# A change to a kernel

A Trainium2 kernel in Tile for eight cores. Each change is traced through the code before it is run; then its result is given, and at the end why.

## The inputs

From the reference program:

~~~python
kernel_name = 'mk_recurrent_d1_jaxref_r8_ba447c'
~~~

The reference program's inputs, by name, type and shape, before any split over the cores:

~~~text
L0_attn_x: bfloat16 [4, 1024, 128]
L0_attn_w_qkv: bfloat16 [128, 384]
L0_attn_b_qkv: bfloat16 [384]
L0_attn_w_out: bfloat16 [128, 128]
L0_attn_b_out: bfloat16 [128]
L0_ffn_gate_w: bfloat16 [16, 128]
L0_ffn_gate_bias: bfloat16 [16]
L0_ffn_Wg: bfloat16 [16, 64, 128]
L0_ffn_Wu: bfloat16 [16, 64, 128]
L0_ffn_Wd: bfloat16 [16, 128, 64]
L0_ffn_Ws_g: bfloat16 [128, 128]
L0_ffn_Ws_u: bfloat16 [128, 128]
L0_ffn_Ws_d: bfloat16 [128, 128]
~~~

## The kernel

This version passes the check below.

~~~python
from concourse import mybir, bass
BF = mybir.dt.bfloat16
F = mybir.dt.float32
I32 = mybir.dt.int32
AF = mybir.ActivationFunctionType
OP = mybir.AluOpType
AX = mybir.AxisListType
E = mybir.EngineType
NEG = -1.0e30
SCALE = 8 ** -0.5
BOUND = 60.0
def input_shard_spec():
    return {"L0_attn_x": (("core_a", "core_b"), None, None)}
def kernel(tc, ins, outs):
    nc = tc.nc
    with (
        tc.sbuf_pool(name="sb", bufs=1) as sb,
        tc.sbuf_pool(name="wk", bufs=3) as wk,
        tc.psum_pool(name="ps", bufs=1) as ps,
    ):
        with tc.manual_schedule():
            build(tc, nc, ins, outs[0], sb, wk, ps)
def build(tc, nc, ins, out, sb, wk, ps):
    V, S, G, T = nc.vector, nc.scalar, nc.gpsimd, nc.tensor
    def U(name, dt=F):
        return ps.tile([128, 2, 512 if dt is F else 1024], dt, name=name, tag="u", bufs=2)
    def P1(name, shape=(128, 512), dt=F):
        return ps.tile(list(shape), dt, name=name, tag="s", bufs=3)
    def mm(o, l, r, st, sp=True):
        return T.matmul(o, lhsT=l, rhs=r, start=st, stop=sp, skip_group_check=True)
    x = ins["L0_attn_x"]
    xs = sb.tile([128, 8, 128], BF, name="xs")
    xv = x[0].rearrange("(s p) d -> p s d", p=128)
    nc.sync.dma_start(out=xs[:, 0:2, :], in_=xv[:, 0:2, :])
    nc.scalar.dma_start(out=xs[:, 2:5, :], in_=xv[:, 2:5, :])
    nc.sync.dma_start(out=xs[:, 5:8, :], in_=xv[:, 5:8, :])
    S.preload_act_table_set("natural_log_exp_and_others")
    wqkv = sb.tile([128, 384], BF, name="wqkv")
    nc.scalar.dma_start(out=wqkv[:], in_=ins["L0_attn_w_qkv"][:, :])
    brow = sb.tile([1, 384], BF, name="brow")
    nc.sync.dma_start(out=brow[:], in_=ins["L0_attn_b_qkv"].rearrange("(o n) -> o n", o=1))
    gw = sb.tile([16, 128], BF, name="gw")
    nc.scalar.dma_start(out=gw[:], in_=ins["L0_ffn_gate_w"][:, :])
    wd = sb.tile([128, 16, 64], BF, name="wd")
    nc.sync.dma_start(out=wd[:], in_=ins["L0_ffn_Wd"].rearrange("e h i -> h e i"))
    wuN = sb.tile([128, 1, 1024], BF, name="wuN")
    nc.sync.dma_start_transpose(out=wuN[:], in_=ins["L0_ffn_Wu"].rearrange("e i h -> (e i) h"))
    wsT = [sb.tile([128, 1, 128], BF, name=f"wsT{i}") for i in range(3)]
    for i, k in ((1, "L0_ffn_Ws_u"), (0, "L0_ffn_Ws_g"), (2, "L0_ffn_Ws_d")):
        nc.sync.dma_start_transpose(out=wsT[i][:], in_=ins[k][:, :])
    wgN = sb.tile([128, 1, 1024], BF, name="wgN")
    nc.sync.dma_start_transpose(out=wgN[:], in_=ins["L0_ffn_Wg"].rearrange("e i h -> (e i) h"))
    gb = sb.tile([128, 16], BF, name="gb")
    nc.sync.dma_start(out=gb[:], in_=ins["L0_ffn_gate_bias"].rearrange("(o n) -> o n", o=1).to_broadcast([128, 16]))
    wo = sb.tile([128, 128], BF, name="wo")
    nc.sync.dma_start(out=wo[0:96, :], in_=ins["L0_attn_w_out"][32:128, :])
    nc.sync.dma_start(out=wo[96:128, :], in_=ins["L0_attn_w_out"][0:32, :])
    bo = sb.tile([1, 128], BF, name="bo")
    nc.sync.dma_start(out=bo[:], in_=ins["L0_attn_b_out"].rearrange("(o n) -> o n", o=1))
    par_sp = nc.sync.snap(nc.sync.partition_id() % 2)
    xo = sb.tile([128, 2, 256], BF, name="xo")
    for jp in range(2):
        for jj in range(2):
            nc.sync.dma_start(out=xo[64 * jj : 64 * jj + 64, jp, :].rearrange("t (e d) -> t e d", e=2),
                              in_=x[0, bass.ds(par_sp * 128 + 512 * jp + 256 * jj, 128)].rearrange("(t e) d -> t e d", e=2))
    fill = sb.tile([128, 512], BF, name="fill")
    V.memset(fill[:], 0.0)
    ones = sb.tile([1, 128], BF, name="ones")
    V.memset(ones[:], 1.0)
    qG = sb.tile([128, 4, 512], BF, name="qG")
    for a in range(4):
        V.memset(qG[:, a, :], 0.0)
    eps = sb.tile([128, 1], F, name="eps")
    V.memset(eps[:], 1e-5)
    par_v = nc.vector.snap(nc.vector.partition_id() % 2)
    vG = sb.tile([128, 8, 4, 9], BF, name="vG")
    V.memset(vG[:, :, :, 8:9], 1.0)
    vL = sb.tile([128, 8, 4, 25], BF, name="vL")
    V.memset(vL[:, :, :, 24:25], 1.0)
    gs8 = sb.tile([128, 4, 8], F, name="gs8")
    V.memset(gs8[:], NEG)
    idn = sb.tile([128, 128], BF, name="idn")
    G.memset(idn[:], 0.0)
    G.affine_select(out=idn[:], in_=idn[:], compare_op=OP.not_equal, fill=1.0, base=0, pattern=[[-1, 128]], channel_multiplier=1)
    xnT = sb.tile([128, 9 * 128], BF, name="xnT")
    G.memset(xnT[:, 0:128], 0.0)
    prow = sb.tile([1, 2, 4, 32], BF, name="prow")
    G.memset(prow[:], 0.0)
    c2 = sb.tile([1, 2], BF, name="c2")
    G.memset(c2[:, 0:1], NEG)
    G.memset(c2[:, 1:2], 0.0)
    for t, row in ((1, 27), (0, 9)):
        V.tensor_copy(prow[:, t, :, row : row + 1], c2[:, bass.ds(par_v, 1)].unsqueeze(1).to_broadcast([1, 4, 1]))
    wqk = sb.tile([128, 4, 4, 32], BF, name="wqk")
    G.memset(wqk[:], 0.0)
    bqk = sb.tile([1, 4, 4, 32], BF, name="bqk")
    G.memset(bqk[:], 0.0)
    G.memset(bqk[:, 0, :, 9:10], 1.0)
    G.memset(bqk[:, 1, :, 8:9], 1.0)
    G.memset(bqk[:, 2, :, 27:28], 1.0)
    G.memset(bqk[:, 3, :, 24:27], 1.0)
    wq, wk_, wv_ = wqkv[:, 0:128], wqkv[:, 128:256], wqkv[:, 256:384]
    bq, bk, bv = brow[:, 0:128], brow[:, 128:256], brow[:, 256:384]
    rm4 = sb.tile([128, 3, 4], F, name="rm4")
    G.memset(rm4[:], 1.0)
    G.affine_select(out=rm4[:], in_=rm4[:], compare_op=OP.is_ge, fill=0.0, base=0, pattern=[[-8, 3], [-32, 4]], channel_multiplier=1)
    G.affine_select(out=rm4[:], in_=rm4[:], compare_op=OP.is_ge, fill=0.0, base=7, pattern=[[8, 3], [32, 4]], channel_multiplier=-1)
    G.affine_select(out=rm4[:], in_=rm4[:], compare_op=OP.not_equal, fill=1.0, base=-24, pattern=[[-1, 3], [-32, 4]], channel_multiplier=1)
    G.affine_select(out=rm4[:], in_=rm4[:], compare_op=OP.not_equal, fill=1.0, base=-27, pattern=[[0, 3], [-32, 4]], channel_multiplier=1)
    rmask = sb.tile([128, 3], F, name="rmask")
    for i, src in ((1, wk_), (0, wq)):
        G.tensor_copy(wqk[:, 2 + i, :, 0:24], src[:, 32:128].rearrange("p (a d) -> p a d", a=4))
        G.tensor_copy(wqk[:, i, :, 0:8], src[:, 0:32].rearrange("p (a d) -> p a d", a=4))
    for i, src in ((0, bq), (1, bk)):
        G.tensor_copy(bqk[:, i, :, 0:8], src[:, 0:32].rearrange("p (a d) -> p a d", a=4))
        G.tensor_copy(bqk[:, 2 + i, :, 0:24], src[:, 32:128].rearrange("p (a d) -> p a d", a=4))
    w4 = wqk[:].rearrange("p t a c -> p t (a c)")
    b4 = bqk[:].rearrange("p t a c -> p t (a c)")
    pr = prow[:].rearrange("p t a c -> p t (a c)")
    maskL = sb.tile([128, 32], BF, name="maskL")
    G.memset(maskL[:], 3.0e38)
    for h in range(2):
        sl = maskL[64 * h : 64 * h + 64, :]
        G.affine_select(out=sl, in_=sl, compare_op=OP.is_ge, fill=0.0, base=0, pattern=[[-1, 32]], channel_multiplier=1)
        G.affine_select(out=sl, in_=sl, compare_op=OP.is_ge, fill=0.0, base=32, pattern=[[1, 32]], channel_multiplier=-1)
    hblk = sb.tile([128, 16], F, name="hblk")
    G.memset(hblk[:], 1.0)
    G.affine_select(out=hblk[:], in_=hblk[:], compare_op=OP.is_ge, fill=0.0, base=0, pattern=[[-8, 16]], channel_multiplier=1)
    G.affine_select(out=hblk[:], in_=hblk[:], compare_op=OP.is_ge, fill=0.0, base=7, pattern=[[8, 16]], channel_multiplier=-1)
    maskD = sb.tile([128, 128], BF, name="maskD")
    G.memset(maskD[:], 0.0)
    G.affine_select(out=maskD[:], in_=maskD[:], compare_op=OP.is_ge, fill=NEG, base=0, pattern=[[1, 128]], channel_multiplier=-1)
    r3 = sb.tile([96, 3], F, name="r3")
    G.memset(r3[:], 1.0)
    G.affine_select(out=r3[:], in_=r3[:], compare_op=OP.is_ge, fill=0.0, base=0, pattern=[[-32, 3]], channel_multiplier=1)
    G.affine_select(out=r3[:], in_=r3[:], compare_op=OP.is_ge, fill=0.0, base=31, pattern=[[32, 3]], channel_multiplier=-1)
    i3 = sb.tile([96, 32], BF, name="i3")
    G.tensor_tensor(i3[:], idn[0:96, 0:32], idn[0:96, 32:64], OP.add)
    G.tensor_tensor(i3[:], i3[:], idn[0:96, 64:96], OP.add)
    pg = ps.tile([128, 512], F, name="pg", tag="w", bufs=1)
    mm(pg[:], fill[:, 0:128], fill[:], True, False)
    def warm(n, cols=368):
        for i in range(n):
            mm(pg[:, 144 : 144 + cols], fill[:, 0:128], fill[:, 0:cols], False)
    warm(75, 70)
    bst = sb.tile([128, 8, 6], F, name="bst")
    mv = sb.tile([128, 8, 2], F, name="mv")
    lnv = sb.tile([128, 8], F, name="lnv")
    rstd = sb.tile([128, 8], F, name="rstd")
    nmr = sb.tile([128, 8], F, name="nmr")
    xn = sb.tile([128, 8, 128], BF, name="xn")
    tp = [P1(f"tp{h}", (128, 544), BF) for h in range(2)]
    wdT = sb.tile([128, 8, 128], BF, name="wdT")
    wdv = wd[:].rearrange("h e i -> h (e i)").rearrange("h (p r) -> h r p", r=8)
    wgv = wgN[:, 0, :].rearrange("d (p r) -> d r p", r=8)
    wuv = wuN[:, 0, :].rearrange("d (p r) -> d r p", r=8)
    def wgT(r):
        return wgv[:, r, :] if r < 8 else wsT[0][:, 0, :]
    def wuT(r):
        return wuv[:, r, :] if r < 8 else wsT[1][:, 0, :]
    def wdTr(r):
        return wdT[:, r, :] if r < 8 else wsT[2][:, 0, :]
    gwT = sb.tile([128, 16], BF, name="gwT")
    bcol = sb.tile([128, 8], F, name="bcol")
    bab = sb.tile([128, 2], F, name="bab")
    bvc = sb.tile([128, 1], BF, name="bvc")
    def rs(h):
        r = slice(4 * h, 4 * h + 4)
        S.activation(lnv[:, r], mv[:, r, 1], AF.Ln, bias=eps[:, 0:1])
        S.activation(rstd[:, r], lnv[:, r], AF.Exp, scale=-0.5)
    def nrm_s(lo, hi):
        V.scalar_tensor_tensor(nmr[:, lo:hi], mv[:, lo:hi, 0], -1.0, rstd[:, lo:hi], OP.mult, OP.mult)
        for s in range(lo, hi):
            S.activation(xn[:, s, :], xs[:, s, :], AF.Identity, bias=nmr[:, s : s + 1], scale=rstd[:, s : s + 1])
    def nrm_v(s):
        V.tensor_scalar(xn[:, s, :], xs[:, s, :], mv[:, s, 0:1], rstd[:, s : s + 1], OP.subtract, OP.mult)
    for s in range(4):
        V.bn_stats(bst[:, s, :], xs[:, s, :])
    for s in range(4):
        V.bn_aggr(mv[:, s, :], bst[:, s, :])
    rs(0)
    for s in range(4, 8):
        V.bn_stats(bst[:, s, :], xs[:, s, :])
    for s in range(4, 8):
        V.bn_aggr(mv[:, s, :], bst[:, s, :])
    nrm_s(0, 1)
    rs(1)
    for s in range(1, 4):
        nrm_v(s)
    nrm_s(6, 7)
    T.transpose(tp[1][:, 512:528], gw[:], idn[0:16, 0:16])
    for s in range(4):
        T.transpose(tp[0][:, 128 * s : 128 * s + 128], xn[:, s, :], idn[:])
    nrm_v(4)
    nrm_v(5)
    nrm_v(7)
    V.tensor_copy(xnT[:, bass.ds((1 - par_v) * 128, 512)], tp[0][:, 0:512])
    misc = P1("misc")
    for i, row in enumerate([b4[:, t, :] for t in range(4)] + [bq, bk]):
        mm(misc[:, i : i + 1], row, ones[:, 0:1], i == 0)
    mm(misc[0:96, 6:7], bv[:, 32:128], ones[:, 0:1], False)
    mm(misc[96:128, 6:7], bv[:, 0:32], ones[:, 0:1], False)
    wtp = ps.tile([128, 2, 1024], BF, name="wtp", tag="u", bufs=2)
    for r in range(8):
        T.transpose(wtp[:, 0, 128 * r : 128 * r + 128], wdv[:, r, :], idn[:])
    S.copy(wdT[:].rearrange("p r h -> p (r h)"), wtp[:, 0, :])
    for s in range(4, 8):
        T.transpose(tp[1][:, 128 * (s % 4) : 128 * (s % 4) + 128], xn[:, s, :], idn[:])
    warm(1)
    V.tensor_copy(xnT[:, bass.ds((1 - par_v) * 128 + 512, 512)], tp[1][:, 0:512])
    own = xnT[:, 128 : 128 + 1024].rearrange("p (j two t) -> p j two t", j=4, two=2)[:, :, 0, :]
    V.tensor_copy(bcol[:, 0:7], misc[:, 0:7])
    V.tensor_reduce(rmask[:], rm4[:], AX.X, OP.add)
    V.tensor_copy(gwT[:], tp[1][:, 512:528])
    qT = [sb.tile([128, 512], BF, name=f"qT{t}") for t in range(2)]
    kT = [sb.tile([128, 1024], BF, name=f"kT{t}") for t in range(2)]
    qL = sb.tile([128, 3, 512], BF, name="qL")
    bm = sb.tile([128, 4], F, name="bm")
    bmax = sb.tile([1, 1], F, name="bmax")
    flag = sb.tile([1, 1], I32, name="flag")
    lgv = misc[:, 64:128]
    def kproj(t):
        pk = U("pk")
        for hb in range(2):
            mm(pk[:, hb, :], w4[:, 2 * t + 1, :], xnT[:, 512 * hb : 512 * hb + 512], True, hb == 1)
        mm(pk[:, 0, 0:128], pr[:, t, :], ones[:], False)
        S.activation(kT[t][:], pk[:].rearrange("p b n -> p (b n)"), AF.Identity, bias=bcol[:, 2 * t + 1 : 2 * t + 2])
    def qproj(t):
        pq = P1("pq")
        mm(pq[:], w4[:, 2 * t, :], own, True)
        return pq
    e_ = sb.tile([128, 64], F, name="e_")
    na = sb.tile([128, 64], F, name="na")
    pc = [P1("pc0")]
    mm(pc[0][:], wk_, xnT[:, 0:512], True)
    pq1 = qproj(1)
    pc.append(U("pc1"))
    mm(pc[1][:, 0, :], wk_, xnT[:, 512:1024], True)
    S.activation(qT[1][:], pq1[:], AF.Identity, bias=bcol[:, 2:3])
    xnO = sb.tile([128, 512], BF, name="xnO")
    G.tensor_copy(xnO[:].rearrange("p (j t) -> p j t", j=4), own)
    for r in range(3):
        G.tensor_scalar(qL[:, r, :], qT[1][:], rmask[:, r : r + 1], 0.0, OP.mult, OP.add)
    V.tensor_reduce(bm[:, 0:1], pc[0][:], AX.X, OP.max, apply_absolute_value=True)
    V.tensor_reduce(bm[:, 3:4], pc[1][:, 0, :], AX.X, OP.max, apply_absolute_value=True)
    kproj(1)
    pcq = P1("pcq")
    mm(pcq[:], wq, own, True)
    for j in range(4):
        mm(lgv[:, 16 * j : 16 * j + 16], own[:, j, :], gwT[:], True)
    V.tensor_reduce(bm[:, 1:2], pcq[:], AX.X, OP.max, apply_absolute_value=True)
    V.scalar_tensor_tensor(bab[:], bcol[:, 4:6], -1.0, bcol[:, 4:6], OP.mult, OP.max)
    V.tensor_tensor(bm[:, 0:1], bm[:, 0:1], bm[:, 3:4], OP.max)
    V.tensor_tensor(bm[:, 0:1], bm[:, 0:1], bab[:, 1:2], OP.add)
    V.scalar_tensor_tensor(bm[:, 2:3], bm[:, 1:2], bab[:, 0:1], bm[:, 0:1], OP.add, OP.mult)
    kproj(0)
    mm(misc[0:1, 130:146], bm[:, 2:3], hblk[:], True)
    pq0 = qproj(0)
    V.tensor_copy(bvc[:], bcol[:, 6:7])
    V.tensor_reduce(bmax[:], misc[0:1, 130:146], AX.X, OP.max)
    V.tensor_scalar(flag[:], bmax[:], BOUND / SCALE, None, OP.is_lt)
    S.activation(qT[0][:], pq0[:], AF.Identity, bias=bcol[:, 0:1])
    for a in range(4):
        G.tensor_copy(qG[32 * a : 32 * a + 32, a, :], qT[0][32 * a : 32 * a + 32, :])
    S.activation(na[:], lgv, AF.Abs)
    S.activation(e_[:], na[:], AF.Exp, scale=-1.0)
    sc = sb.tile([128, 64], F, name="sc")
    rc = sb.tile([128, 64], F, name="rc")
    V.scalar_tensor_tensor(sc[:], lgv, 0.0, e_[:], OP.is_ge, OP.max)
    pw = U("pw")
    for g in (1, 0):
        for i in range(4):
            j, cp = (4 * g + i) // 2, i % 2
            for p2 in range(2):
                st = 128 * (2 * j + 1) + 64 * cp + 32 * p2 - 32
                mm(pw[64 * p2 : 64 * p2 + 64, g, 96 * i : 96 * i + 96], xnT[:, st : st + 64], wv_[:, 32:128], True)
    pv = P1("pv")
    for s in range(8):
        mm(pv[:, 32 * s : 32 * s + 32], xnT[:, 128 * s : 128 * s + 128], wv_[:, 0:32], True)
    for g in (1, 0):
        V.tensor_copy(vL[:, 4 * g : 4 * g + 4, :, 0:24].rearrange("p s a d -> p (s a) d"), pw[:, g, 0:384].rearrange("p (x d) -> p x d", d=24))
    S.copy(vG[:, :, :, 0:8].rearrange("p s h d -> p (s h) d"), pv[:, 0:256].rearrange("p (x d) -> p x d", d=8))
    warm(4)
    safe = nc.values_load(flag[0:1, 0:1], engines=(E.PE, E.DVE, E.Activation, E.Pool), min_val=0, max_val=1)
    with tc.If(safe == 0):
        true_max(tc, nc, sb, U, P1, mm, qT, kT, qL, qG, rmask, maskD, idn)
    sel16 = sb.tile([16, 128], BF, name="sel16")
    G.memset(sel16[:], 1.0)
    G.affine_select(out=sel16[:], in_=sel16[:], compare_op=OP.is_ge, fill=0.0, base=0, pattern=[[1, 128]], channel_multiplier=-8)
    G.affine_select(out=sel16[:], in_=sel16[:], compare_op=OP.is_ge, fill=0.0, base=7, pattern=[[-1, 128]], channel_multiplier=8)
    sf = sb.tile([128, 4, 4, 4], F, name="sf")
    hi = sb.tile([128, 16, 2], F, name="hi")
    s2 = sb.tile([128, 16, 2], F, name="s2")
    s1 = sb.tile([128, 4, 4], F, name="s1")
    m8 = sb.tile([128, 4, 8], F, name="m8")
    off = sb.tile([128, 4, 4], F, name="off")
    mk = sb.tile([128, 4, 16], F, name="mk")
    m9 = sb.tile([128, 4, 8], F, name="m9")
    sel = sb.tile([128, 4, 16], F, name="sel")
    ws = sb.tile([128, 4], F, name="ws")
    cw = sb.tile([128, 4, 16], BF, name="cw")
    cwT = sb.tile([16, 512], BF, name="cwT")
    cwb = sb.tile([128, 512], BF, name="cwb")
    up = sb.tile([128, 9, 512], BF, name="up")
    bo2 = sb.tile([1, 128], BF, name="bo2")
    sc4 = sc[:].rearrange("p (j e) -> p j e", j=4)
    sfx = sf[:].rearrange("p j g e -> p (j g) e")
    def route0():
        V.tensor_scalar(rc[:], e_[:], 1.0, None, OP.add)
        V.reciprocal(rc[:], rc[:])
    def route1():
        V.tensor_tensor(sc[:], sc[:], rc[:], OP.mult)
        V.tensor_tensor(sf[:].rearrange("p j g e -> p j (g e)"), sc4, gb[:].unsqueeze(1).to_broadcast([128, 4, 16]), OP.add)
    def route2():
        V.tensor_tensor(hi[:], sfx[:, :, 0:2], sfx[:, :, 2:4], OP.max)
        V.tensor_tensor(s2[:], sfx[:, :, 0:2], sfx[:, :, 2:4], OP.add)
        V.tensor_tensor(s1[:].rearrange("p j g -> p (j g)"), hi[:, :, 0], hi[:, :, 1], OP.add)
        V.tensor_tensor(s2[:, :, 0], s2[:, :, 0], s2[:, :, 1], OP.max)
    def route3():
        V.tensor_tensor(gs8[:, :, 0:4], s1[:], s2[:, :, 0].rearrange("p (j g) -> p j g", j=4), OP.max)
        for j in range(4):
            V.max(m8[:, j, :], gs8[:, j, :])
    def route4():
        V.tensor_tensor(off[:], gs8[:, :, 0:4], m8[:, :, 1:2].to_broadcast([128, 4, 4]), OP.is_lt)
    def route5():
        V.scalar_tensor_tensor(
            mk[:].rearrange("p j (g e) -> p (j g) e", g=4),
            off[:].rearrange("p j g -> p (j g)").unsqueeze(2).to_broadcast([128, 16, 4]),
            NEG, sfx, OP.mult, OP.add)
    def route6():
        for j in range(4):
            V.max(m9[:, j, :], mk[:, j, :])
    def route7():
        V.tensor_tensor(sel[:], mk[:], m9[:, :, 3:4].to_broadcast([128, 4, 16]), OP.is_ge)
    def route8():
        V.tensor_tensor(sel[:], sel[:], sc4, OP.mult)
    def route9():
        V.tensor_reduce(ws[:], sel[:], AX.X, OP.add)
    def route10():
        V.tensor_scalar(ws[:], ws[:], 1e-20, 0.4, OP.add, OP.mult)
    def route11():
        V.reciprocal(ws[:], ws[:])
    def route12():
        V.tensor_tensor(cw[:], sel[:], ws[:].unsqueeze(2).to_broadcast([128, 4, 16]), OP.mult)
    pcwb = [None, None]
    def cwt():
        pcwb[0] = P1("pcw", (128, 1024), BF)
        for j in range(4):
            T.transpose(pcwb[0][0:16, 128 * j : 128 * j + 128], cw[:, j, :], idn[:])
        V.tensor_copy(cwT[:], pcwb[0][0:16, 0:512])
    def cwbc():
        pcb = P1("pcb")
        mm(pcb[:], sel16[:], cwT[:], True)
        V.tensor_copy(cwb[:], pcb[:])
    def upm(r):
        pu = P1("pu")
        mm(pu[:], wuT(r), xnO[:], True)
        if r < 8:
            V.tensor_tensor(up[:, r, :], pu[:], cwb[:], OP.mult)
        else:
            V.tensor_copy(up[:, r, :], pu[:])
    def outbias():
        pbo = P1("pbo")
        mm(pbo[0:1, 0:128], bvc[:], wo[:], True)
        V.tensor_tensor(bo2[:], pbo[0:1, 0:128], bo[:], OP.add)
    ctxT = [sb.tile([128, 256], BF, name=f"ctxT{jp}") for jp in range(2)]
    acc = []
    po = []
    def l_scores(jp, ap):
        u = U("ul")
        for jj in range(2):
            for c in range(4):
                for b in range(2):
                    a = 2 * ap + b
                    q0 = 128 * (2 * jp + jj) + 32 * c
                    k0 = 128 * (2 * (2 * jp + jj) + 1) + 32 * (c - 1)
                    col = 192 * jj + 96 * (c // 2)
                    p0 = 64 * (c % 2)
                    mm(u[p0 : p0 + 64, b, col : col + 96], kT[1][32 * a : 32 * a + 32, k0 : k0 + 64],
                       qL[32 * a : 32 * a + 32, :, q0 : q0 + 32], True)
        return u, 384
    def l_mask(jp, ap, pt):
        v = pt[:, :, 0:384].rearrange("p b (x q) -> p b x q", q=32)
        V.tensor_tensor(v, v, maskL[:].unsqueeze(1).unsqueeze(1).to_broadcast([128, 2, 12, 32]), OP.min)
    def l_out(jp, ap, pt):
        if not acc:
            acc.extend(P1(f"acc{p2}") for p2 in range(2))
        for jj in range(2):
            for b in range(2):
                for c in range(4):
                    a = 2 * ap + b
                    p2, cp = c % 2, c // 2
                    col = 192 * jj + 96 * cp
                    o = 100 * (2 * jj + cp) + 25 * a
                    mm(acc[p2][0:96, o : o + 25], pt[64 * p2 : 64 * p2 + 64, b, col : col + 96],
                       vL[64 * p2 : 64 * p2 + 64, 2 * (2 * jp + jj) + cp, a, :], True)
    cL = [sb.tile([96, 2, 2, 2, 96], BF, name=f"cL{jp}") for jp in range(2)]
    rl = sb.tile([96, 2, 16], F, name="rl")
    rlm = sb.tile([96, 2, 16, 3], F, name="rlm")
    def l_norm(jp):
        av = [acc[p2][0:96, 0:400].rearrange("p (x n) -> p x n", n=25) for p2 in range(2)]
        for p2 in range(2):
            V.reciprocal(rl[:, p2, :], av[p2][:, :, 24])
        V.tensor_tensor(rlm[:].rearrange("p b x r -> p (b x) r"), rl[:].rearrange("p b x -> p (b x)").unsqueeze(2).to_broadcast([96, 32, 3]),
                        r3[:].unsqueeze(1).to_broadcast([96, 32, 3]), OP.mult)
        for p2 in range(2):
            V.tensor_tensor(cL[jp][:, :, :, p2, :].rearrange("p j c (a r d) -> p (j c) a r d", a=4, r=3),
                            acc[p2][0:96, 0:400].rearrange("p (x a n) -> p x a n", a=4, n=25)[:, :, :, 0:24].rearrange("p x a (r d) -> p x a r d", d=8),
                            rlm[:, p2, :, :].rearrange("p (x a) r -> p x a r", a=4).unsqueeze(4).to_broadcast([96, 4, 4, 3, 8]), OP.mult)
    def l_tr(jp):
        ptl = P1("ptl")
        for x in range(8):
            mm(ptl[0:96, 32 * x : 32 * x + 32], cL[jp][:, x // 4, (x // 2) % 2, x % 2, :], i3[:], True)
        V.tensor_copy(ctxT[jp][0:96, :], ptl[0:96, 0:256])
    def g_scores(hp, slots):
        u = U("ug")
        n = 0
        for s in slots:
            w = 512 - 128 * (s // 2)
            for b in range(2):
                mm(u[:, b, n : n + w], kT[0][:, 128 * s : 128 * s + 128], qG[:, 2 * hp + b, 512 - w : 512], True)
            n += w
        return u, n
    def g_mask(hp, slots, pt):
        n = 0
        for s in slots:
            if s % 2:
                v = pt[:, :, n : n + 128]
                G.affine_select(out=v, in_=v, compare_op=OP.is_ge, fill=0.0, base=0, pattern=[[0, 2], [1, 128]], channel_multiplier=-1)
            n += 512 - 128 * (s // 2)
    def g_out(hp, slots, pt):
        n = 0
        for s in slots:
            for b in range(2):
                a = 2 * hp + b
                for j in range(s // 2, 4):
                    c = n + 128 * (j - s // 2)
                    mm(pg[:, 36 * j + 9 * a : 36 * j + 9 * a + 9], pt[:, b, c : c + 128], vG[:, s, a, :], False)
            n += 512 - 128 * (s // 2)
    cG = [sb.tile([128, 2, 32], BF, name=f"cG{jp}") for jp in range(2)]
    rg = sb.tile([128, 2, 8], F, name="rg")
    def g_norm(jp):
        gv = pg[:, 72 * jp : 72 * jp + 72].rearrange("p (h n) -> p h n", n=9)
        V.reciprocal(rg[:, jp, :], gv[:, :, 8])
        V.tensor_tensor(cG[jp][:].rearrange("p j (h d) -> p (j h) d", d=8), gv[:, :, 0:8], rg[:, jp, :].unsqueeze(2).to_broadcast([128, 8, 8]), OP.mult)
    def g_tr(jp):
        ptg = P1("ptg", (128, 1024), BF)
        for jj in range(2):
            T.transpose(ptg[96:128, 128 * jj : 128 * jj + 128], cG[jp][:, jj, :], idn[:], tile_position=(0, 96))
        V.tensor_copy(ctxT[jp][96:128, :], ptg[96:128, 0:256])
    def oproj(jp):
        if not po:
            po.append(P1("po", (128, 2, 2, 128)))
        mm(po[0][:, jp, :, :], ones[:, 0:128], bo2[:].unsqueeze(1).to_broadcast([1, 2, 128]), jp == 0, False)
        for e in range(2):
            mm(po[0][:, jp, e, :], ctxT[jp][:].rearrange("d (t e) -> d e t", e=2)[:, e, :], wo[:], False)
    L = [("l", 1, 0), ("l", 1, 1), ("l", 0, 0), ("l", 0, 1)]
    GU = [("g", hp, sl) for sl in ((0,), (1,), (2,), (3,), (4, 5), (6, 7)) for hp in range(2)]
    units = [L[0], L[1], GU[0], GU[1], L[2], GU[2], GU[3], L[3]] + GU[4:]
    side = {
        0: [route0, route1, route2],
        1: [route3, outbias, route4, route5],
        2: [route6],
        3: [lambda: l_norm(1), route7, route8, route9],
        4: [route10, lambda: l_tr(1), lambda: upm(8), route11, route12],
        5: [cwt],
        6: [cwbc],
        7: [lambda: upm(0)],
        8: [lambda: upm(1)],
        9: [lambda: l_norm(0), lambda: upm(2)],
        10: [lambda: l_tr(0), lambda: upm(3)],
        11: [lambda: upm(4)],
        12: [lambda: upm(5)],
        13: [lambda: g_norm(0), lambda: upm(6)],
        14: [lambda: g_tr(0), lambda: upm(7)],
        15: [lambda: oproj(0)],
    }
    every = [sb.tile([128, 8, 256], BF, name=f"every{h}") for h in range(2)]
    mine = [sb.tile([128, 256], BF, name=f"mine{h}") for h in range(2)]
    with tc.collective(replica_groups=[list(range(8))], shared_outs=[e[:] for e in every], sems=2) as cc:
        sco = {}
        def scores(i):
            if i < len(units):
                t = units[i]
                sco[i] = l_scores(*t[1:]) if t[0] == "l" else g_scores(*t[1:])
        pts = {}
        def outp(i):
            t = units[i]
            (l_out if t[0] == "l" else g_out)(*t[1:], pts[i])
        scores(0)
        scores(1)
        due = {}
        for i in range(len(units)):
            due.setdefault(i + 1, []).append(i)
        for i in range(len(units)):
            u, n = sco[i]
            t = units[i]
            pt = pts[i] = wk.tile([128, 2, 512], BF, name="pt", bufs=4)
            S.activation(pt[:, :, 0:n], u[:, :, 0:n], AF.Exp, scale=SCALE)
            (l_mask if t[0] == "l" else g_mask)(*t[1:], pt)
            scores(i + 2)
            for k in due.get(i, []):
                outp(k)
            for f in side.get(i, []):
                f()
        for k in due.get(len(units), []):
            outp(k)
        act = sb.tile([128, 2, 9, 256], BF, name="act")
        order = [8, 0, 1, 2, 3, 4, 5, 6, 7]
        steps = [(h, r) for h in (0, 1) for r in order]
        hg = {}
        py = {}
        def hgm(k):
            if k >= len(steps):
                return
            h, r = steps[k]
            if k % 4 == 0:
                hg["t"] = U("hg")
            hg[k] = hg["t"][:, (k % 4) // 2, 256 * (k % 2) : 256 * (k % 2) + 256]
            mm(hg[k], wgT(r), xnO[:, 256 * h : 256 * h + 256], True)
        def down(k):
            h, r = steps[k]
            if r == 8:
                py[h] = P1(f"py{h}", (128, 2, 128))
                for e in range(2):
                    mm(py[h][:, e, :], xnO[:, 256 * h : 256 * h + 256].rearrange("d (t e) -> d e t", e=2)[:, e, :], idn[:], e == 0, False)
            av = act[:, h, r, :].rearrange("d (t e) -> d e t", e=2)
            for e in range(2):
                mm(py[h][:, e, :], av[:, e, :], wdTr(r), False, r == 7)
        gt = sb.tile([128, 2, 256], BF, name="gt")
        vo = sb.tile([128, 2, 256], F, name="vo")
        def finish(h):
            S.activation(gt[:, h, :], py[h][:].rearrange("p e d -> p (e d)"), AF.Silu)
            V.tensor_tensor(vo[:, h, :], gt[:, h, :], po[0][:, h, :, :].rearrange("p e d -> p (e d)"), OP.mult)
            V.tensor_tensor(mine[h][:], vo[:, h, :], xo[:, h, :], OP.add)
            cc.remote_dma_broadcast_einops(every[h][:], mine[h][:], remote_sem=cc.sems[h], repeat="R p f -> S p R f")
        g_norm(1)
        for k in range(6):
            hgm(k)
        g_tr(1)
        oproj(1)
        for k, (h, r) in enumerate(steps):
            sg = wk.tile([128, 256], BF, name="sg")
            S.activation(sg[:], hg[k], AF.Silu)
            V.tensor_tensor(act[:, h, r, :], sg[:], up[:, r, 256 * h : 256 * h + 256], OP.mult)
            hgm(k + 6)
            down(k)
            if k == 10:
                finish(0)
        finish(1)
        ov = out.rearrange("b (h jj p t e) d -> h jj p t b (e d)", h=2, jj=2, p=2, e=2)
        for h in (0, 1):
            cc.wait_inc(cc.sems[h], 16, acquire=[every[h][:]])
            ev = every[h][:].rearrange("(jj t) (b p) f -> jj p t b f", jj=2, p=2)
            for jj in range(2):
                for p in range(2):
                    (nc.sync if jj == 0 else nc.scalar).dma_start(out=ov[h, jj, p], in_=ev[jj, p])
def true_max(tc, nc, sb, U, P1, mm, qT, kT, qL, qG, rmask, maskD, idn):
    V, G, T = nc.vector, nc.gpsimd, nc.tensor
    band = sb.tile([128, 160], BF, name="band")
    G.memset(band[:], 0.0)
    G.affine_select(out=band[:], in_=band[:], compare_op=OP.is_ge, fill=NEG, base=0, pattern=[[1, 160]], channel_multiplier=-1)
    G.affine_select(out=band[:], in_=band[:], compare_op=OP.is_ge, fill=NEG, base=32, pattern=[[-1, 160]], channel_multiplier=1)
    selm = sb.tile([16, 2, 4, 32], BF, name="selm")
    G.memset(selm[:], 0.0)
    G.affine_select(out=selm[:, 0, :, 8:9], in_=selm[:, 0, :, 8:9], compare_op=OP.not_equal, fill=1.0, base=0, pattern=[[-1, 4], [0, 1]], channel_multiplier=1)
    G.affine_select(out=selm[:, 1, :, 24:27], in_=selm[:, 1, :, 24:27], compare_op=OP.not_equal, fill=1.0, base=-4, pattern=[[-3, 4], [-1, 3]], channel_multiplier=1)
    kL = sb.tile([128, 3, 1024], BF, name="kL")
    for r in range(3):
        V.tensor_scalar(kL[:, r, :], kT[1][:], rmask[:, r : r + 1], None, OP.mult)
    pt = P1("fpt", (128, 1024), BF)
    fu = [U("fu0"), U("fu1")]
    nm = sb.tile([128, 16], F, name="nm")
    nmb = sb.tile([128, 16], BF, name="nmb")
    mT = sb.tile([16, 512], BF, name="mT")
    for j in range(4):
        ns = 2 * j + 2
        for a in range(4):
            u = fu[a % 2]
            uf = u[:].rearrange("p b n -> p (b n)")
            for lo in range(0, ns, 4):
                hi = min(lo + 4, ns)
                mm(uf[:, 128 * lo : 128 * hi], qT[0][32 * a : 32 * a + 32, 128 * j : 128 * j + 128], kT[0][32 * a : 32 * a + 32, 128 * lo : 128 * hi], True, hi != ns)
            mm(uf[:, 128 * ns - 128 : 128 * ns], maskD[:], idn[:], False)
            V.tensor_reduce(nm[:, a : a + 1], uf[:, 0 : 128 * ns], AX.X, OP.max)
        for a in range(4):
            u = fu[a % 2]
            k0 = 128 * (2 * j + 1) - 32
            mm(u[:, 0, 0:480], idn[:], band[:].unsqueeze(1).to_broadcast([128, 3, 160]), True, False)
            mm(u[:, 0, 0:480], qT[1][32 * a : 32 * a + 32, 128 * j : 128 * j + 128], kL[32 * a : 32 * a + 32, :, k0 : k0 + 160], False)
            V.tensor_reduce(nm[:, 4 + 3 * a : 7 + 3 * a], u[:, 0, 0:480].rearrange("p (r n) -> p r n", r=3), AX.X, OP.max)
        V.tensor_scalar(nmb[:], nm[:], -1.0, None, OP.mult)
        T.transpose(pt[0:16, 0:128], nmb[:], idn[:])
        V.tensor_copy(mT[:, 128 * j : 128 * j + 128], pt[0:16, 0:128])
    for t in range(2):
        mm(fu[t][:, 0, :], selm[:, t, :, :].rearrange("p a c -> p (a c)"), mT[:], True)
        V.tensor_tensor(qT[t][:], qT[t][:], fu[t][:, 0, :], OP.add)
    for r in range(3):
        V.tensor_scalar(qL[:, r, :], qT[1][:], rmask[:, r : r + 1], None, OP.mult)
    for a in range(4):
        V.tensor_copy(qG[32 * a : 32 * a + 32, a, :], qT[0][32 * a : 32 * a + 32, :])
~~~

## The check

Each version is built for the chip and then run in the instruction-level simulator with its race detector on. The run must end, and the outputs must be finite and agree with the reference within bounds. A version can fail by a data race, a semaphore race, a deadlock, NaN or inf, wrong values, a read of memory that it has not written, or a refusal by the build. The simulator fills memory that was never written with NaN and refuses most reads of bytes that still belong to an earlier tile. Tile gives a tile its slot at its first write; tiles of one tag take their slots in the order in which the code first writes them, while other ready work may be reordered; a deadlock over slots is found when the kernel is built.

## Change 1, to the kernel above

~~~diff
--- before.py
+++ after.py
@@ -266,21 +266,16 @@
     S.activation(e_[:], na[:], AF.Exp, scale=-1.0)
     sc = sb.tile([128, 64], F, name="sc")
     rc = sb.tile([128, 64], F, name="rc")
-    V.scalar_tensor_tensor(sc[:], lgv, 0.0, e_[:], OP.is_ge, OP.max)
-    pw = U("pw")
+    pw = {g: P1(f"pw{g}", (128, 384)) for g in (1, 0)}
     for g in (1, 0):
         for i in range(4):
             j, cp = (4 * g + i) // 2, i % 2
             for p2 in range(2):
                 st = 128 * (2 * j + 1) + 64 * cp + 32 * p2 - 32
-                mm(pw[64 * p2 : 64 * p2 + 64, g, 96 * i : 96 * i + 96], xnT[:, st : st + 64], wv_[:, 32:128], True)
-    pv = P1("pv")
+                mm(pw[g][64 * p2 : 64 * p2 + 64, 96 * i : 96 * i + 96], xnT[:, st : st + 64], wv_[:, 32:128], True)
     for s in range(8):
-        mm(pv[:, 32 * s : 32 * s + 32], xnT[:, 128 * s : 128 * s + 128], wv_[:, 0:32], True)
-    for g in (1, 0):
-        V.tensor_copy(vL[:, 4 * g : 4 * g + 4, :, 0:24].rearrange("p s a d -> p (s a) d"), pw[:, g, 0:384].rearrange("p (x d) -> p x d", d=24))
-    S.copy(vG[:, :, :, 0:8].rearrange("p s h d -> p (s h) d"), pv[:, 0:256].rearrange("p (x d) -> p x d", d=8))
-    warm(4)
+        mm(pg[:, 144 + 32 * s : 176 + 32 * s], xnT[:, 128 * s : 128 * s + 128], wv_[:, 0:32], False)
+    S.copy(vG[:, :, :, 0:8].rearrange("p s h d -> p (s h) d"), pg[:, 144:400].rearrange("p (x d) -> p x d", d=8))
     safe = nc.values_load(flag[0:1, 0:1], engines=(E.PE, E.DVE, E.Activation, E.Pool), min_val=0, max_val=1)
     with tc.If(safe == 0):
         true_max(tc, nc, sb, U, P1, mm, qT, kT, qL, qG, rmask, maskD, idn)
@@ -305,7 +300,10 @@
     bo2 = sb.tile([1, 128], BF, name="bo2")
     sc4 = sc[:].rearrange("p (j e) -> p j e", j=4)
     sfx = sf[:].rearrange("p j g e -> p (j g) e")
+    def vcopy(g):
+        V.tensor_copy(vL[:, 4 * g : 4 * g + 4, :, 0:24].rearrange("p s a d -> p (s a) d"), pw[g][:].rearrange("p (x d) -> p x d", d=24))
     def route0():
+        V.scalar_tensor_tensor(sc[:], lgv, 0.0, e_[:], OP.is_ge, OP.max)
         V.tensor_scalar(rc[:], e_[:], 1.0, None, OP.add)
         V.reciprocal(rc[:], rc[:])
     def route1():
@@ -487,8 +485,11 @@
         def outp(i):
             t = units[i]
             (l_out if t[0] == "l" else g_out)(*t[1:], pts[i])
+        vcopy(1)
+        vcopy(0)
         scores(0)
         scores(1)
+        warm(3)
         due = {}
         for i in range(len(units)):
             due.setdefault(i + 1, []).append(i)
~~~

### Trace

1. Hunks in order.
   - Hunk 1a removes the `sc` comparison, which read `lgv` (columns 64:128 of `misc`, tag "s"), from before the `tc.If`.
   - Hunk 1b replaces `pw = U("pw")` (tag "u") with two tiles `P1(f"pw{g}", (128, 384))` of tag "s", bufs=3, and retargets the 16 V-projection matmuls.
   - Hunk 1c drops `pv` (tag "s"). Its eight matmuls now go to `pg[:, 144 + 32 * s : 176 + 32 * s]` with start False, and `S.copy` into `vG` reads `pg[:, 144:400]`.
   - Hunk 1d removes both `vL` copies and `warm(4)` from before the `tc.If`.
   - Hunk 2 defines `vcopy(g)` and puts the `sc` comparison at the head of `route0`.
   - Hunk 3 calls `vcopy(1)`, `vcopy(0)` before `scores(0)`, and `warm(3)` after `scores(1)`.

2. Shapes of the `pw` tiles. For g=1, i=0: j=2, cp=0, p2=0 gives st = 128·5 − 32 = 608. The output is `pw[1][0:64, 0:96]` from `xnT[:, 608:672]` and 96 weight columns. For g=1, i=3, p2=1: j=3, cp=1, st = 896+64+32−32 = 960, so the output is `pw[1][64:128, 288:384]` from columns 960:1024. For g=0, i=0, p2=0: st = 96. Columns 0:384 are written on both 64-partition halves, and `vcopy` reads exactly those 384 as 16×24. The destination `vL[:, 4g:4g+4, :, 0:24]` is also 16×24. Each tile is 384·4 = 1536 bytes, inside one 2 KiB bank. Each matmul has start True and none accumulates, so clearing bits elsewhere in the bank costs nothing. Shapes and values agree.

3. Is `pg` a sound target without a start flag? The Trainium skill's PSUM page says that a matmul without `first_mm` adds where the bit is set and overwrites where it is clear. `mm(pg[:], fill[:, 0:128], fill[:], True, False)` writes all 512 columns with products of `V.memset(fill[:], 0.0)`, setting every bit. `warm(75, 70)` touches columns 144:214 and `warm(1)` touches 144:512, all adding zero. For s=0 the output is columns 144:176, for s=3 it is 240:272, for s=7 it is 368:400. Each is written once, onto zero, so the sum equals the old `pv`. The copy's view of 144:400 is 32×8, the same as `pv[:, 0:256]`.

4. Does the V data in `pg` disturb the global attention sums? `g_out` writes at `36 * j + 9 * a`; its largest end is 36·3 + 9·3 + 9 = 144. The V data begins at 144. `g_norm` reads 72·jp to 72·jp+72, at most 144. `warm(3)` adds zeros to 144:512 after the `vG` copy in code, and nothing reads those columns later. The same-bank accesses of TensorE and ScalarE to one tensor are tracked by Tile. This place holds no error.

5. The moved comparison: `sc` is written in `route0` and first read in `route1` (`sc[:], sc[:], rc[:]`), both in `side[0]` in that order. `e_` is not rewritten before then. As values this is fine. As a lifetime it stretches `misc`: its last reader is now in `side[0]`, which runs at i=0 of the unit loop, after the `tc.If`.

6. How are the three slots of tag "s" filled up to that point? First writes, in code order:
   - tp1 (the `gw` transpose), tp0, misc: three slots.
   - pc0 and pq1 follow the releases of tp0 and tp1, after their copies to `xnT` and `gwT`.
   - pcq follows pc0, released by the `bm` reduction. pq0 follows pq1, released by the `qT[1]` activation.
   - pw1 follows pcq, released by `V.tensor_reduce(bm[:, 1:2], pcq[:], ...)`. pw0 follows pq0, released by the `qT[0]` activation.

   So up to pw0 nothing blocks. The holders are then misc, pw1 and pw0.

7. Who needs a tag "s" slot next? After `values_load` comes `with tc.If(safe == 0): true_max(...)`. Inside it, `pt = P1("fpt", (128, 1024), BF)` takes tag "s", bufs=3. Its first write is `T.transpose(pt[0:16, 0:128], nmb[:], idn[:])`, at j=0. It is the fourth tile wanted while three are held. Which holder can be released before it?
   - pw1: last reader `vcopy(1)`, placed after the `tc.If`, inside the collective block.
   - pw0: last reader `vcopy(0)`, likewise after.
   - misc: last reader the `sc` comparison in `route0`, after both.

   None has its last reader before the conditional. In the old code the `sc` comparison, the `vL` copies and the `vG` copy all stood ahead of it, so misc and pv were finished and `pw` lay in tag "u".

8. Can the later readers move ahead of the conditional and free a slot? `vcopy(1)` depends only on `pw1` and `vL`, so as data it is ready. But the whole build runs in `with tc.manual_schedule()`, and the readers are written after the block. An `If` is scheduled as one discrete unit, and its inside cannot interleave with instructions outside. VectorE is a strict FIFO: `true_max` issues the next j's `V.tensor_reduce` and `V.tensor_copy(mT..., pt...)` before `vcopy`. Hence the transpose into `fpt` waits for a release by a VectorE instruction queued behind the conditional, while VectorE waits inside it for that transpose. This is a cycle. Hoisting across the conditional would break it, and no printed line does that.

9. Does the flag being 1 at run time help? `values_load` gives a run-time value, and both paths must have slots assigned when the kernel is built. Skipping the branch in the simulator does not remove the slot request of `fpt` from the build.

10. Tag "u" after the change: fu0 and fu1 need two slots. Their predecessors are the two `pk` tiles, each released by its `kT` activation before the conditional. The later `ul` tiles follow `fu`'s last adds. No block arises there.

11. Remaining places. `vcopy` is a VectorE copy from one PSUM tile into SBUF, which is legal. `S.copy` from PSUM is legal. After the conditional, pbo and acc would follow the releases in order. The closure names `pw`, `lgv` and `e_` are bound in `build` before use.

12. Weighing. The arithmetic of the change is sound: the riskiest-looking value path, V into `pg`, closes on the zero `fill` matmul. The slot count does not close: misc, pw1 and pw0 hold all three slots of tag "s" across the conditional, whose `fpt` needs a fourth, and their only last readers lie beyond it. The forecast is a deadlock over slots found at build; the small remaining chance is that the scheduler lifts `vcopy` above the block.

Verdict before the run: it deadlocks (chance of passing: 6 in 100).

### Result

The version deadlocked.

~~~text
concourse.bass_interp.DeadlockException: Deadlock detected!
Tile fpt_499 (needed by I-478, BassTileConditionalBlock from kernel.py::280) is waiting for a slot of tag 's' of pool 'ps' (bufs=3); all of that tag's slots are held by misc_350, pw0_439, pw1_438.
If the tiles on a line above must be live at the same time, raise bufs= for their tag or give some of them another tag.
Core 0, ins I-633, InstMemset from kernel.py::283 deadlocked waiting for instruction I-478, BassTileConditionalBlock from kernel.py::280 to start in instruction I-633
Core 0, ins I-634, InstTensorScalarAffineSelect from kernel.py::284 deadlocked waiting for instruction I-633, InstMemset from kernel.py::283 to complete in instruction I-634
Core 0, ins I-635, InstTensorScalarAffineSelect from kernel.py::285 deadlocked waiting for instruction I-634, InstTensorScalarAffineSelect from kernel.py::284 to complete in instruction I-635
Core 0, ins I-665, InstRemoteDMABroadcastHostgenTriggerAnt from kernel.py::478 deadlocked waiting for instruction I-635, InstTensorScalarAffineSelect from kernel.py::285 to start in instruction I-665
Core 0, ins I-666, InstRegisterAlu from kernel.py::478 deadlocked waiting for instruction I-665, InstRemoteDMABroadcastHostgenTriggerAnt from kernel.py::478 to start in instruction I-666
Core 0, ins I-667, InstTensorCopy from kernel.py::304 deadlocked waiting for instruction I-478, BassTileConditionalBlock from kernel.py::280 to start in instruction I-667
Core 0, ins I-668, InstTensorCopy from kernel.py::304 deadlocked waiting for instruction I-667, InstTensorCopy from kernel.py::304 to start in instruction I-668
Core 0, ins I-670, InstMatmult from kernel.py::30 deadlocked waiting for instruction I-625, InstTensorScalarPtr from kernel.py::600 to complete in instruction I-670
Core 0, ins I-670, InstMatmult from kernel.py::30 deadlocked waiting for instruction I-626, InstTensorScalarPtr from kernel.py::600 to complete in instruction I-670
Core 0, ins I-670,
~~~

## Trying a fix

Step 7 found this fault: the message has fpt_499, needed by conditional block I-478, waiting on tag 's' (bufs=3) while misc_350, pw0_439 and pw1_438 hold its slots. A repair can release one holder ahead of the block; the `sc` comparison, last reader of `misc`, suffices and leaves both deferred `vL` copies.

~~~diff
--- before.py
+++ after.py
@@ -267,4 +267,5 @@
     sc = sb.tile([128, 64], F, name="sc")
     rc = sb.tile([128, 64], F, name="rc")
+    V.scalar_tensor_tensor(sc[:], lgv, 0.0, e_[:], OP.is_ge, OP.max)
     pw = {g: P1(f"pw{g}", (128, 384)) for g in (1, 0)}
     for g in (1, 0):
@@ -304,5 +305,4 @@
         V.tensor_copy(vL[:, 4 * g : 4 * g + 4, :, 0:24].rearrange("p s a d -> p (s a) d"), pw[g][:].rearrange("p (x d) -> p x d", d=24))
     def route0():
-        V.scalar_tensor_tensor(sc[:], lgv, 0.0, e_[:], OP.is_ge, OP.max)
         V.tensor_scalar(rc[:], e_[:], 1.0, None, OP.add)
         V.reciprocal(rc[:], rc[:])
~~~

With the comparison ahead of the `tc.If`, `misc` has no later reader, so only pw1 and pw0 cross the block and `fpt` gets the third slot. It is released by the block's end; `vcopy` frees the other two before acc0, acc1 and `pbo` need three. No slot or bank is added. The remaining risk is a fault that the build failure hid, perhaps around the V data in `pg`, whose sums trace clean. That risk is small. Chance of passing: 91 in 100.

The patched version passed the check.

The run confirms that releasing `misc` ahead of the conditional is enough for the build, and it shows no fault behind it; the patched version was not run on a chip. The patch cures the fault. It gives up the deferral of the `sc` comparison and keeps both deferred `vL` copies and the V data in `pg`. `vcopy(1)` moved ahead of the `tc.If` is another place to mend by the same count, untested.

## Why change 1 failed

The deciding rule comes from the message, the language's scheduling of an `If` as one unit and the written order that `tc.manual_schedule()` keeps: a block that first writes a tile of a tag inside it cannot start while all of that tag's slots are held by tiles that it does not use, so with the same tags and `bufs` some holder's last use must be written ahead of the block. Before the change the `sc` comparison, the `qT[0]` activation and the `vG` copy, last readers of `misc`, `pq0` and `pv`, stood ahead of it, and `pw` lay in tag `u`.

On a chip. The build stops while the instructions are being ordered, so no program exists and nothing reaches a chip.

The trace in hindsight. The forecast was right, and step 7 decided it. Step 8 reached the cycle with one false detail: "VectorE waits inside it for that transpose". The message shows that the whole block never starts, and the first copy of `vcopy` waits for it to start.

Steps 2 and 4 hold on a recount: 608:672, 960:1024, 1536 bytes per tile and the end column 144.

The result settles the doubt left in step 12: the copies were not lifted above the block. It also bears out step 9, since the build needs the slot whatever the flag. The pass of the patched version agrees with steps 3 and 4 on the V data in `pg`.

To carry over. When a change defers the last use of a pool tile past a `tc.If`, or moves a tile into another tag, count the tiles of each tag that are written before the conditional and still read or written after it, and add those first written inside its arms. A total within `bufs`, with the tiles written before it and last used inside its arms counted too, rules out this fault, whichever arm the flag selects.
